# A change to a kernel

A Trainium2 kernel in raw Bass. Each change is traced through the code before it is run; then its result is given, and at the end why.

## The inputs

From the reference program:

~~~python
kernel_name = 'mk_adj_ffn_d1_adj_r2_86e5a4'
~~~

The reference program's inputs, by name, type and shape:

~~~text
x: float32 [512, 128]
adj: int32 [512, 512]
L0_gnn_h_neigh: float32 [512, 128]
L0_gnn_Wq: float32 [128, 128]
L0_gnn_bq: float32 [128]
L0_gnn_Wk: float32 [128, 128]
L0_gnn_bk: float32 [128]
L0_gnn_Wv: float32 [128, 128]
L0_gnn_bv: float32 [128]
L0_gnn_Wo: float32 [128, 128]
L0_gnn_bo: float32 [128]
L0_gnn_E: float32 [2, 128]
L0_ffn_Wr: float32 [128, 8]
L0_ffn_br: float32 [8]
L0_ffn_ln_g: float32 [8, 128]
L0_ffn_ln_b: float32 [8, 128]
L0_ffn_W1: float32 [8, 128, 512]
L0_ffn_b1: float32 [8, 512]
L0_ffn_W2: float32 [8, 512, 128]
L0_ffn_b2: float32 [8, 128]
~~~

## The kernel

This version passes the check below.

~~~python
from contextlib import ExitStack
import concourse.bass as bass
from concourse import mybir
ALU = mybir.AluOpType
ACT = mybir.ActivationFunctionType
F32 = mybir.dt.float32
F32R = mybir.dt.float32r
BF16 = mybir.dt.bfloat16
I32 = mybir.dt.int32
U32 = mybir.dt.uint32
P = 128
EPS = 1e-5
MASKED = -1e9
LOWEST_MAX = -1e8
TINY = 1e-30
HEAD_ROWS = 32
PARTS = 2
def gnn_ffn_kernel(nc, x, adj, h_neigh, Wq, bq, Wk, bk, Wv, bv, Wo, bo, E, Wr, br, ln_g, ln_b, W1, b1, W2, b2, out):
    T, D = x.shape
    N = h_neigh.shape[0]
    NE, _, F = W1.shape
    NT, NI, FC = T // P, N // P, F // P
    DH = 16
    H = D // DH
    G = 4
    NG = H // G
    HT = 2
    NHALF = NT // HT
    TOK = HT * P
    NU = NHALF * NG
    KROWS = 96
    MAXROW = 4 * DH
    WARM0, WARM1, WARM2 = 6, 0, 0
    assert D == P and N == 512 and T == 512 and H == 8
    NS_U = HT * G
    NIP = NI // 2
    NX_U = NIP * G
    LEAD = NS_U + 6
    NP_RING = 2 * G
    NXE_RING = 3
    NH_RING = 8
    HALF_E = NE * FC
    C_E1, C_BK, C_BQ, NEARLY = 0, 1, 2, 3
    C_B1, C_G, C_B = NEARLY, NEARLY + NE * FC, NEARLY + NE * FC + NE
    NROWS = NE * FC + 2 * NE
    with ExitStack() as ctx:
        def sb(name, shape, dt):
            return ctx.enter_context(nc.sbuf_tensor(name, shape, dt))
        def sem(name):
            return ctx.enter_context(nc.semaphore(name))
        bank = [ctx.enter_context(nc.psum_tensor(f"bank{i}", [P, 512], F32)) for i in range(8)]
        S_BANK, X_BANK, O_BANK, MISC = [0, 1], [2, 3, 4], [5, 6], 7
        x_sb = sb("x_sb", [P, NT, D], F32)
        adj_sb = sb("adj_sb", [P, NT, N], I32)
        hn_sb = sb("hn_sb", [P, NI, D], F32)
        w_sb = sb("w_sb", [P, 3, D], F32)
        wo_sb = sb("wo_sb", [P, D], F32)
        row_e1 = sb("row_e1", [1, D], F32)
        rows_qk = sb("rows_qk", [2, D], F32)
        rows = sb("rows", [NROWS, D], F32)
        bv_bc = sb("bv_bc", [P, D], F32)
        bo_bc = sb("bo_bc", [P, D], F32)
        br_bc = sb("br_bc", [P, NE], F32)
        wr_sb = sb("wr_sb", [P, NE], F32)
        b2_sb = sb("b2_sb", [NE, D], F32)
        w1_sb = sb("w1_sb", [P, NE, F], F32)
        w2_sb = sb("w2_sb", [P, NE, FC, D], F32)
        ident = sb("ident", [P, P], F32)
        identb = sb("identb", [P, P], BF16)
        pick_q = sb("pick_q", [P, PARTS, H, MAXROW], F32R)
        pick_k = sb("pick_k", [P, PARTS, H, MAXROW], F32R)
        warm = sb("warm", [P, 512], BF16)
        scrap = sb("scrap", [P, 1], F32)
        half_pow = sb("half_pow", [P, NT], F32)
        euler = sb("euler", [P, HT], F32)
        expert_no = sb("expert_no", [P, NE], F32)
        stats = sb("stats", [P, NT, 6], F32)
        mv = sb("mv", [P, NT, 2], F32)
        var_eps = sb("var_eps", [P, NT], F32)
        rstd = sb("rstd", [P, NT], F32)
        xn1 = sb("xn1", [P, NT, D], F32)
        xb = sb("xb", [P, NT, D], F32)
        xn1T = sb("xn1T", [P, T], F32)
        wT = sb("wT", [P, 4, D], F32)
        cols = sb("cols", [P, NEARLY + NROWS], F32)
        msgT = sb("msgT", [P, N], F32)
        q_full = sb("q_full", [P, TOK], F32)
        q_part = sb("q_part", [P, PARTS, T], F32R)
        k_part = sb("k_part", [P, PARTS, N], F32R)
        QA = sb("QA", [KROWS, H, T], F32R)
        KA = sb("KA", [KROWS, H, N], F32R)
        Va = sb("Va", [P, NI, H, HEAD_ROWS], F32)
        maskb = sb("maskb", [P, NT, N], BF16)
        maskT = sb("maskT", [P, NI, T], BF16)
        junk = sb("junk", [P, 2, N], BF16)
        mx = sb("mx", [P, NU, NS_U], F32)
        nmax = sb("nmax", [P, NU, NS_U], F32)
        nmax_part = sb("nmax_part", [P, NU, HT, PARTS, G], F32R)
        nmaxT = sb("nmaxT", [PARTS * G, NU, TOK], F32)
        PT = sb("PT", [P, NP_RING, 512], F32)
        O_sb = sb("O_sb", [P, NU, TOK], F32)
        den = sb("den", [P, NU, HT * G], F32)
        rden = sb("rden", [P, NU, HT * G], F32)
        o_nat = sb("o_nat", [P, NHALF, HT, H, DH], F32)
        o_natT = sb("o_natT", [P, NHALF, TOK], F32)
        x2 = sb("x2", [P, NT, D], F32)
        stats2 = sb("stats2", [P, NT, 6], F32)
        mv2 = sb("mv2", [P, NT, 2], F32)
        vw = sb("vw", [P, NT, 2], F32)
        rvw = sb("rvw", [P, NT, 2], F32)
        sw = sb("sw", [P, NT], F32)
        sdb = sb("sdb", [P, NT], F32)
        xn2 = sb("xn2", [P, NT, D], F32)
        xn2T = sb("xn2T", [P, NHALF, TOK], F32)
        logits = sb("logits", [P, NT, NE], F32)
        top = sb("top", [P, NT, 8], F32)
        top_at = sb("top_at", [P, NT, 8], U32)
        top_no = sb("top_no", [P, NT, 2], F32)
        gap = sb("gap", [P, NT], F32)
        egap = sb("egap", [P, NT], F32)
        dgap = sb("dgap", [P, NT], F32)
        wtop = sb("wtop", [P, NT, 2], F32)
        wfirst = sb("wfirst", [P, NT, NE], F32)
        wsecond = sb("wsecond", [P, NT, NE], F32)
        wexp = sb("wexp", [P, NT, NE], F32)
        wexpT = sb("wexpT", [NE, NHALF, TOK], F32)
        w1_part = sb("w1_part", [P, NE, PARTS, F], F32R)
        xe = sb("xe", [P, NXE_RING, TOK], F32)
        k_full = xe[:, 0:N // TOK, :].rearrange("p a n -> p (a n)")
        xe_part = sb("xe_part", [P, NXE_RING, PARTS, TOK], F32R)
        hid = PT[:, :, 0:TOK]
        acc = sb("acc", [P, 2, NT, D], F32)
        in_hn, in_wo, in_rows, in_bc, in_adj = (sem(n) for n in ("in_hn", "in_wo", "in_rows", "in_bc", "in_adj"))
        in_x = [sem(f"in_x_{half}") for half in range(NHALF)]
        in_e1, in_bias_rows, in_wk, in_wq, in_wv = (sem(n) for n in ("in_e1", "in_bias_rows", "in_wk", "in_wq", "in_wv"))
        e1_ready, cols_early_ready, early_done = sem("e1_ready"), sem("cols_early_ready"), sem("early_done")
        wq_done, wk_done, wv_done, wqT_ready, wkT_ready, wvT_ready, khi_ready = (
            sem(n) for n in ("wq_done", "wk_done", "wv_done", "wqT_ready", "wkT_ready", "wvT_ready", "khi_ready"))
        va_const_ready, expert_no_ready, warm_ready, half_pow_ready = (
            sem(n) for n in ("va_const_ready", "expert_no_ready", "warm_ready", "half_pow_ready"))
        in_adj2, in_bc2 = sem("in_adj2"), sem("in_bc2")
        in_small, in_w1, in_w2 = sem("in_small"), [sem(f"in_w1_{e}") for e in range(NE)], [sem(f"in_w2_{e}") for e in range(NE)]
        ident_ready, pick_zero, pick_ready, const_ready, pool_step = sem("ident_ready"), sem("pick_zero"), sem("pick_ready"), sem("const_ready"), sem("pool_step")
        dve_step, act_step = sem("dve_step"), sem("act_step")
        var1_ready, rstd1_ready, xn1_ready, xn1T_ready = sem("var1_ready"), sem("rstd1_ready"), sem("xn1_ready"), sem("xn1T_ready")
        xT_done, w_done, hT_done, rows_done, wo_done, q_done, k_done, v_done, mT_done = (
            sem(n) for n in ("xT_done", "w_done", "hT_done", "rows_done", "wo_done", "q_done", "k_done", "v_done", "mT_done"))
        wT_ready, cols_ready, msgT_ready, kfull_ready, qpart_ready, kpart_ready = (
            sem(n) for n in ("wT_ready", "cols_ready", "msgT_ready", "kfull_ready", "qpart_ready", "kpart_ready"))
        va_ready, maskb_ready, maskT_ready, woT_ready, xb_ready = (
            sem(n) for n in ("va_ready", "maskb_ready", "maskT_ready", "woT_ready", "xb_ready"))
        maskb2_ready = sem("maskb2_ready")
        picked, heads_ready = sem("picked"), sem("heads_ready")
        s_done, s_used = sem("s_done"), sem("s_used")
        nmax_ready, nmaxT_done, nmaxT_ready, nmax_in = sem("nmax_ready"), sem("nmaxT_done"), sem("nmaxT_ready"), sem("nmax_in")
        st_done, exp_done, pv_done, o_ready = sem("st_done"), sem("exp_done"), sem("pv_done"), sem("o_ready")
        oT_done, onat_ready, onatT_done, onatT_ready, proj_done, x2_ready = (
            sem(n) for n in ("oT_done", "onat_ready", "onatT_done", "onatT_ready", "proj_done", "x2_ready"))
        vw_ready, rvw_ready, xn2_ready, xn2T_done, xn2T_ready = (
            sem(n) for n in ("vw_ready", "rvw_ready", "xn2_ready", "xn2T_done", "xn2T_ready"))
        logits_done, gap_ready, egap_ready, wexp_ready, wexpT_done, wexpT_ready, b2_done, acc0_ready, logits_used = (
            sem(n) for n in ("logits_done", "gap_ready", "egap_ready", "wexp_ready", "wexpT_done", "wexpT_ready", "b2_done", "acc0_ready", "logits_used"))
        oT_used = sem("oT_used")
        w1hi_ready, w1part_ready, xe_ready, f1_done, hid_ready, f2_done, y_used, stored = (
            sem(n) for n in ("w1hi_ready", "w1part_ready", "xe_ready", "f1_done", "hid_ready", "f2_done", "y_used", "stored"))
        block = ctx.enter_context(nc.Block())
        unit = [(half, g) for half in range(NHALF) for g in range(NG)]
        picks = [(what, pair) for pair in range(H // 2) for what in (0, 1)]
        picks += [(2, pair) for pair in range(H // 2)]
        PICK_BANK = [4, 6, 3]
        def tile_of(r):
            return r // 2 % HT, 2 * (r // (2 * HT)) + r % 2
        @block.sync
        def _(sp):
            sp.dma_start(x_sb[:, 0:HT, :], x[0:TOK, :].rearrange("(t p) d -> p t d", p=P)).then_inc(in_x[0], 16)
            sp.dma_start(w_sb[:, 1, :], Wk).then_inc(in_wk, 16)
            sp.dma_start(rows_qk[0:1, :], bk.rearrange("(a d) -> a d", a=1)).then_inc(in_bias_rows, 16)
            sp.dma_start(rows_qk[1:2, :], bq.rearrange("(a d) -> a d", a=1)).then_inc(in_bias_rows, 16)
            sp.dma_start(adj_sb[:, 0:HT, :], adj[0:TOK, :].rearrange("(t p) n -> p t n", p=P)).then_inc(in_adj, 16)
            sp.dma_start(w_sb[:, 2, :], Wv).then_inc(in_wv, 16)
            sp.dma_start(adj_sb[:, HT:NT, :], adj[TOK:T, :].rearrange("(t p) n -> p t n", p=P)).then_inc(in_adj2, 16)
            sp.dma_start(bv_bc[:], bv.partition_broadcast(P)).then_inc(in_bc, 16)
            sp.dma_start(wo_sb[:], Wo).then_inc(in_wo, 16)
            sp.dma_start(rows[0:NE * FC, :], b1.rearrange("e (c p) -> (e c) p", p=P)).then_inc(in_rows, 16)
            sp.dma_start(rows[NE * FC:NE * FC + NE, :], ln_g).then_inc(in_rows, 16)
            sp.dma_start(rows[NE * FC + NE:NROWS, :], ln_b).then_inc(in_rows, 16)
            for e in range(NE):
                sp.dma_start(w1_sb[:, e, :], W1[e]).then_inc(in_w1[e], 16)
            for u, (half, g) in enumerate(unit):
                sp.wait_ge(nmaxT_ready, u + 1)
                sp.dma_start(QA[MAXROW:MAXROW + PARTS, G * g:G * g + G, half * TOK:(half + 1) * TOK].bitcast(F32),
                             nmaxT[:, u, :]).then_inc(nmax_in, 16)
                if u < NE // 2:
                    for e in (2 * u, 2 * u + 1):
                        sp.dma_start(w2_sb[:, e, :, :], W2[e].rearrange("(c p) d -> p c d", p=P)).then_inc(in_w2[e], 16)
            for half in range(NHALF):
                sp.wait_ge(y_used, NE * (half + 1))
                sp.dma_start(out[half * TOK:(half + 1) * TOK, :].rearrange("(t p) d -> p t d", p=P),
                             acc[:, (NE - 1) % 2, half * HT:(half + 1) * HT, :]).then_inc(stored, 16)
            sp.wait_ge(stored, 16 * NHALF)
        @block.gpsimd
        def _(pool):
            steps = [0]
            def step(ins):
                steps[0] += 1
                ins.then_inc(pool_step, 1)
                pool.wait_ge(pool_step, steps[0])
            pool.dma_start(row_e1[:], E[1:2, :]).then_inc(in_e1, 16)
            step(pool.memset(ident[:], 0.0))
            pool.affine_select(out=ident[:], in_=ident[:], compare_op=ALU.not_equal, fill=1.0, base=0,
                               pattern=[[-1, P]], channel_multiplier=1).then_inc(ident_ready, 1)
            pool.memset(half_pow[:], -0.5)
            step(pool.memset(euler[:], 2.718281828459045))
            def rest_rows(dst, value):
                rest[0] += 1
                pool.memset(dst.bitcast(F32), value).then_inc(const_ready, 1)
            def first_rstd(half):
                pool.wait_ge(const_ready, rest[0])
                pool.wait_ge(var1_ready, half + 1)
                pool.tensor_tensor(rstd[:, half * HT:(half + 1) * HT], var_eps[:, half * HT:(half + 1) * HT],
                                   half_pow[:, 0:HT], ALU.pow).then_inc(rstd1_ready, 1)
                pool.wait_ge(rstd1_ready, half + 1)
            rest = [0]
            rest_rows(QA[MAXROW:KROWS, 0:G, 0:TOK], 0.0)
            first_rstd(0)
            rest_rows(KA[MAXROW:KROWS, 0:G, :], 1.0)
            first_rstd(1)
            rest_rows(QA[MAXROW:KROWS, G:H, 0:TOK], 0.0)
            rest_rows(KA[MAXROW:KROWS, G:H, :], 1.0)
            pool.wait_ge(const_ready, rest[0])
            step(pool.memset(identb[:], 0.0))
            pool.affine_select(out=identb[:], in_=identb[:], compare_op=ALU.not_equal, fill=1.0, base=0,
                               pattern=[[-1, P]], channel_multiplier=1).then_inc(ident_ready, 1)
            step(pool.memset(Va[:], 0.0))
            pool.memset(Va[:, :, :, DH:DH + 1], 1.0).then_inc(va_const_ready, 1)
            pool.wait_ge(va_const_ready, 1)
            rest_rows(QA[MAXROW:KROWS, :, TOK:T], 0.0)
            pool.wait_ge(const_ready, rest[0])
            pool.wait_ge(in_adj2, 16)
            for t in range(HT, NT):
                pool.tensor_scalar(maskb[:, t, :], adj_sb[:, t, :], 0.0, MASKED, ALU.is_equal, ALU.mult).then_inc(maskb2_ready, 1)
            pool.iota(expert_no[:], pattern=[[1, NE]], base=0, channel_multiplier=0,
                      allow_small_or_imprecise_dtypes=True).then_inc(expert_no_ready, 1)
            pool.dma_start(bo_bc[:], bo.partition_broadcast(P)).then_inc(in_bc2, 16)
            pool.dma_start(br_bc[:], br.partition_broadcast(P)).then_inc(in_bc2, 16)
            pool.dma_start(wr_sb[:], Wr).then_inc(in_small, 16)
            pool.dma_start(b2_sb[:], b2).then_inc(in_small, 16)
            pool.wait_ge(in_bc2, 32)
            for t in range(NT):
                last = pool.tensor_tensor(xb[:, t, :], x_sb[:, t, :], bo_bc[:], ALU.add)
            last.then_inc(xb_ready, 1)
            def w1_rest(e):
                pool.wait_ge(w1hi_ready, e + 1)
                pool.tensor_tensor(w1_part[:, e, 1, :], w1_sb[:, e, :], w1_part[:, e, 0, :].bitcast(F32),
                                   ALU.subtract).then_inc(w1part_ready, 1)
            for e in range(NE // 2):
                w1_rest(e)
            for half in range(NHALF):
                ts = slice(half * HT, (half + 1) * HT)
                pool.wait_ge(vw_ready, half + 1)
                pool.tensor_tensor(rvw[:, ts, :].rearrange("p t k -> p (t k)"), vw[:, ts, :].rearrange("p t k -> p (t k)"),
                                   half_pow[:], ALU.pow).then_inc(rvw_ready, 1)
                pool.wait_ge(gap_ready, half + 1)
                pool.tensor_tensor(egap[:, ts], euler[:], gap[:, ts], ALU.pow).then_inc(egap_ready, 1)
                if half == 0:
                    for e in range(NE // 2, NE):
                        w1_rest(e)
        @block.tensor
        def _(pe):
            misc_uses = [(cols_early_ready, 1)]
            def keep_warm(times):
                for _ in range(times):
                    pe.matmul(bank[5][:], warm[:, 0:P], warm[:], start=True, stop=True)
            pe.wait_ge(warm_ready, 1)
            keep_warm(WARM0)
            pe.wait_ge(ident_ready, 1)
            pe.wait_ge(in_hn, 16)
            for i in range(NI):
                last = pe.transpose(bank[2][:, i * P:(i + 1) * P], hn_sb[:, i, :], ident[:])
            last.then_inc(hT_done, 1)
            pe.wait_ge(in_e1, 16)
            pe.transpose(bank[MISC][:, C_E1:C_E1 + 1], row_e1[:], ident[0:1, 0:1]).then_inc(early_done, 1)
            pe.wait_ge(in_wk, 16)
            pe.transpose(bank[1][:, P:2 * P], w_sb[:, 1, :], ident[:]).then_inc(wk_done, 1)
            pe.wait_ge(in_wq, 16)
            pe.transpose(bank[6][:, 0:P], w_sb[:, 0, :], ident[:]).then_inc(wq_done, 1)
            def transpose_xn1(half):
                pe.wait_ge(xn1_ready, half + 1)
                if half == 1:
                    pe.wait_ge(msgT_ready, 1)
                for k in range(HT):
                    last = pe.transpose(bank[(0, 2)[half]][:, k * P:(k + 1) * P], xn1[:, half * HT + k, :], ident[:])
                last.then_inc(xT_done, 1)
            def project_q(half):
                pe.wait_ge(xn1T_ready, half + 1)
                pe.wait_ge(wqT_ready, 1)
                b = bank[(3, 2)[half]][:, half * TOK:(half + 1) * TOK]
                pe.matmul(b, wT[:, 0, :], xn1T[:, half * TOK:(half + 1) * TOK], start=True, stop=True).then_inc(q_done, 1)
            def transpose_wv():
                pe.wait_ge(in_wv, 16)
                pe.wait_ge(wqT_ready, 1)
                pe.transpose(bank[6][:, 0:P], w_sb[:, 2, :], ident[:]).then_inc(wv_done, 1)
            def project_v():
                pe.wait_ge(wvT_ready, 1)
                for i in range(NI):
                    last = pe.matmul(bank[5][:, i * P:(i + 1) * P], msgT[:, i * P:(i + 1) * P], wT[:, 2, :], start=True, stop=True)
                last.then_inc(v_done, 1)
            transpose_xn1(0)
            pe.wait_ge(in_bias_rows, 32)
            pe.wait_ge(e1_ready, 1)
            pe.transpose(bank[MISC][:, C_BK:C_BQ + 1], rows_qk[:], ident[0:2, 0:2]).then_inc(early_done, 1)
            pe.wait_ge(wkT_ready, 1)
            pe.wait_ge(msgT_ready, 1)
            pe.matmul(bank[4][:], wT[:, 1, :], msgT[:], start=True, stop=True).then_inc(k_done, 1)
            project_q(0)
            transpose_wv()
            keep_warm(WARM1)
            def pick(n):
                what, pair = picks[n]
                half = max(what - 1, 0)
                at = slice(0, N) if what == 0 else slice(half * TOK, (half + 1) * TOK)
                src, pick_w = (k_part, pick_k) if what == 0 else (q_part, pick_q)
                if what == 0:
                    pe.wait_ge(kpart_ready, 1)
                else:
                    pe.wait_ge(qpart_ready, half + 1)
                pe.wait_ge(pick_ready, 2 * PARTS)
                if n == 1:
                    pe.wait_ge(wvT_ready, 1)
                if n >= len(PICK_BANK):
                    pe.wait_ge(heads_ready, 2 * (n - len(PICK_BANK) + 1))
                b = bank[PICK_BANK[n % len(PICK_BANK)]]
                for part in range(PARTS):
                    last = pe.matmul(b[:, at], pick_w[:, part, 2 * pair:2 * pair + 2, :].rearrange("p a r -> p (a r)"),
                                     src[:, part, at], start=(part == 0), stop=(part == PARTS - 1))
                last.then_inc(picked, 1)
            def score(n):
                u, r = n // NS_U, n % NS_U
                half, g = unit[u]
                t, j = tile_of(r)
                t += half * HT
                if n == NS_U:
                    pe.wait_ge(const_ready, 4)
                if n == NG * NS_U:
                    pe.wait_ge(const_ready, 5)
                if t % HT == 0:
                    pe.wait_ge(heads_ready, 2 * picks.index((1 + half, (G * g + j) // 2)) + 1 + j % 2)
                if n >= 2:
                    pe.wait_ge(s_used, n - 1)
                pe.matmul(bank[S_BANK[n % 2]][:], QA[:, G * g + j, t * P:(t + 1) * P], KA[:, G * g + j, :],
                          start=True, stop=True).then_inc(s_done, 1)
            def transpose_maxima(u):
                pe.wait_ge(nmax_ready, u + 1)
                misc_free()
                for t in range(HT):
                    last = pe.transpose(bank[MISC][0:PARTS * G, t * P:(t + 1) * P],
                                        nmax_part[:, u, t, :, :].bitcast(F32).rearrange("p a b -> p (a b)"), ident[:])
                last.then_inc(nmaxT_done, 1)
                misc_uses.append((nmaxT_ready, u + 1))
            def misc_free():
                if misc_uses:
                    pe.wait_ge(*misc_uses[-1])
            def transposed_scores(n):
                u, r = n // NX_U, n % NX_U
                half, g = unit[u]
                ip, head = r // G, G * g + r % G
                if r == 0:
                    pe.wait_ge(nmax_in, 16 * (u + 1))
                if n == 0:
                    pe.wait_ge(heads_ready, 2 * len(picks))
                if n % (NG * NX_U) == 0:
                    pe.wait_ge(maskT_ready, half + 1)
                if n >= len(X_BANK):
                    pe.wait_ge(exp_done, n - len(X_BANK) + 1)
                b = bank[X_BANK[n % len(X_BANK)]]
                pe.matmul(b[:], identb[:], maskT[:, 2 * ip:2 * ip + 2, half * TOK:(half + 1) * TOK], start=True, stop=False)
                for k in range(2):
                    i = 2 * ip + k
                    last = pe.matmul(b[:, k * TOK:(k + 1) * TOK], KA[:, head, i * P:(i + 1) * P],
                                     QA[:, head, half * TOK:(half + 1) * TOK], start=False, stop=(k == 1))
                last.then_inc(st_done, 1)
            def weighted_values(q):
                u, ip = q // NIP, q % NIP
                half, g = unit[u]
                if q == 0:
                    pe.wait_ge(va_ready, 1)
                if ip == 0 and u >= 2:
                    pe.wait_ge(o_ready, u - 1)
                pe.wait_ge(exp_done, G * (q + 1))
                for k in range(2):
                    i = 2 * ip + k
                    for j in range(G):
                        last = pe.matmul(bank[O_BANK[u % 2]][HEAD_ROWS * j:HEAD_ROWS * (j + 1), 0:TOK],
                                         Va[:, i, G * g + j, :], PT[:, (G * q + j) % NP_RING, k * TOK:(k + 1) * TOK],
                                         start=(i == 0), stop=(i == NI - 1), skip_group_check=True)
                last.then_inc(pv_done, 1)
            def transpose_output(u):
                pe.wait_ge(o_ready, u + 1)
                misc_free()
                for t in range(HT):
                    last = pe.transpose(bank[MISC][:, t * P:(t + 1) * P], O_sb[:, u, t * P:(t + 1) * P], ident[:])
                last.then_inc(oT_done, 1)
                misc_uses.append((onat_ready, u + 1))
            def transpose_normalised(half):
                misc_free()
                for t in range(HT):
                    last = pe.transpose(bank[MISC][:, t * P:(t + 1) * P],
                                        o_nat[:, half, t, :, :].rearrange("p h d -> p (h d)"), ident[:])
                last.then_inc(onatT_done, 1)
                misc_uses.append((onatT_ready, half + 1))
            def project(half):
                misc_free()
                for t in range(HT):
                    last = pe.matmul(bank[MISC][:, t * P:(t + 1) * P], o_natT[:, half, t * P:(t + 1) * P], wT[:, 3, :],
                                     start=True, stop=True)
                last.then_inc(proj_done, 1)
                misc_uses.append((x2_ready, half + 1))
            def transpose_xn2(half):
                pe.wait_ge(xn2_ready, half + 1)
                misc_free()
                for t in range(HT):
                    last = pe.transpose(bank[MISC][:, t * P:(t + 1) * P], xn2[:, half * HT + t, :], ident[:])
                last.then_inc(xn2T_done, 1)
                misc_uses.append((xn2T_ready, half + 1))
            def route(half):
                pe.wait_ge(in_small, 32)
                misc_free()
                for t in range(HT):
                    last = pe.matmul(bank[MISC][:, t * NE:(t + 1) * NE], xn2T[:, half, t * P:(t + 1) * P], wr_sb[:],
                                     start=True, stop=True)
                last.then_inc(logits_done, 1)
                misc_uses.append((logits_used, half + 1))
            def transpose_weights(half):
                pe.wait_ge(wexp_ready, half + 1)
                misc_free()
                for t in range(HT):
                    last = pe.transpose(bank[MISC][0:NE, t * P:(t + 1) * P], wexp[:, half * HT + t, :], ident[:])
                last.then_inc(wexpT_done, 1)
                misc_uses.append((wexpT_ready, half + 1))
            def output_bias(half):
                misc_free()
                for t in range(HT):
                    last = pe.matmul(bank[MISC][:, t * P:(t + 1) * P], wexpT[:, half, t * P:(t + 1) * P], b2_sb[:],
                                     start=True, stop=True)
                last.then_inc(b2_done, 1)
                misc_uses.append((acc0_ready, half + 1))
            def hidden(n):
                half, e, c = n // HALF_E, n % HALF_E // FC, n % FC
                if c == 0:
                    pe.wait_ge(xe_ready, n // FC + 1)
                    pe.wait_ge(w1part_ready, e + 1)
                if n < len(X_BANK):
                    pe.wait_ge(exp_done, NU * NX_U - len(X_BANK) + n + 1)
                else:
                    pe.wait_ge(hid_ready, n - len(X_BANK) + 1)
                b, z = bank[X_BANK[(NU * NX_U + n) % len(X_BANK)]], (n // FC) % NXE_RING
                w = w1_part[:, e, :, c * P:(c + 1) * P]
                pe.matmul(b[:, 0:TOK], w[:, 0, :], xe_part[:, z, 0, :], start=True, stop=False)
                pe.matmul(b[:, 0:TOK], w[:, 0, :], xe_part[:, z, 1, :], start=False, stop=False)
                pe.matmul(b[:, 0:TOK], w[:, 1, :], xe_part[:, z, 0, :], start=False, stop=True).then_inc(f1_done, 1)
            def expert_out(n):
                e, c, m = n % HALF_E // FC, n % FC, n // FC
                if n < FC:
                    pe.wait_ge(s_used, NU * NS_U)
                if c == 0:
                    pe.wait_ge(in_w2[e], 16)
                    if m >= 2:
                        pe.wait_ge(y_used, m - 1)
                pe.wait_ge(hid_ready, n + 1)
                for t in range(HT):
                    last = pe.matmul(bank[S_BANK[m % 2]][:, t * P:(t + 1) * P], hid[:, n % NH_RING, t * P:(t + 1) * P],
                                     w2_sb[:, e, c, :], start=(c == 0 and t == 0), stop=(c == FC - 1 and t == HT - 1),
                                     skip_group_check=True)
                last.then_inc(f2_done, 1)
            def transpose_masks(half):
                pe.wait_ge(ident_ready, 2)
                if half == 0:
                    pe.wait_ge(maskb_ready, HT)
                else:
                    pe.wait_ge(maskb2_ready, HT)
                misc_free()
                b = bank[MISC][:].bitcast(BF16)
                for i in range(NI):
                    for k in range(HT):
                        last = pe.transpose(b[:, i * TOK + k * P:i * TOK + (k + 1) * P],
                                            maskb[:, half * HT + k, i * P:(i + 1) * P], identb[:])
                last.then_inc(mT_done, 1)
                misc_uses.append((maskT_ready, half + 1))
            pick(0)
            pick(1)
            keep_warm(WARM2)
            pe.wait_ge(const_ready, 2)
            for n in range(NS_U):
                score(n)
                if n < H - 2:
                    pick(n + 2)
            project_v()
            transpose_xn1(1)
            transpose_masks(0)
            project_q(1)
            pe.wait_ge(in_rows, 16 * 3)
            pe.wait_ge(in_wo, 16)
            misc_free()
            pe.transpose(bank[MISC][:, 0:NROWS], rows[:], ident[0:NROWS, 0:NROWS])
            pe.transpose(bank[MISC][:, P:2 * P], wo_sb[:], ident[:]).then_inc(rows_done, 1)
            misc_uses.append((woT_ready, 1))
            for n in range(NS_U, NS_U + 2):
                score(n)
            transpose_maxima(0)
            for n in range(NS_U, len(picks)):
                pick(n)
            for n in range(NS_U + 2, LEAD):
                score(n)
            late = {5: lambda: transpose_masks(1), 13: lambda: transpose_output(0), 21: lambda: transpose_output(1),
                    23: lambda: transpose_normalised(0), 25: lambda: project(0), 27: lambda: transpose_output(2),
                    29: lambda: transpose_xn2(0), 31: lambda: route(0)}
            for n in range(NU * NX_U):
                transposed_scores(n)
                if n + LEAD < NU * NS_U:
                    score(n + LEAD)
                if n % NX_U == 3 and n // NX_U + 1 < NU:
                    transpose_maxima(n // NX_U + 1)
                if n % G == 1 and n >= G + 1:
                    weighted_values(n // G - 1)
                if n in late:
                    late[n]()
            tail = {1: lambda: weighted_values(NU * NIP - 1), 3: lambda: transpose_output(3),
                    6: lambda: transpose_weights(0), 8: lambda: output_bias(0),
                    10: lambda: transpose_normalised(1), 12: lambda: project(1), 17: lambda: transpose_xn2(1),
                    19: lambda: route(1), 25: lambda: transpose_weights(1), 27: lambda: output_bias(1)}
            for n in range(NHALF * HALF_E + FC):
                if n < NHALF * HALF_E:
                    hidden(n)
                if n >= FC:
                    expert_out(n - FC)
                if n in tail:
                    tail[n]()
        @block.scalar
        def _(act):
            steps = [0]
            act.dma_start(hn_sb[:], h_neigh.rearrange("(i p) d -> p i d", p=P)).then_inc(in_hn, 16)
            act.dma_start(w_sb[:, 0, :], Wq).then_inc(in_wq, 16)
            act.dma_start(x_sb[:, HT:NT, :], x[TOK:T, :].rearrange("(t p) d -> p t d", p=P)).then_inc(in_x[1], 16)
            act.wait_ge(warm_ready, 1)
            act.activation(scrap[:], warm[:, 0:1], ACT.Exp)
            act.wait_ge(early_done, 1)
            act.activation(cols[:, C_E1:C_E1 + 1], bank[MISC][:, C_E1:C_E1 + 1], ACT.Copy).then_inc(e1_ready, 1)
            act.wait_ge(e1_ready, 1)
            act.wait_ge(hT_done, 1)
            act.activation(msgT[:], bank[2][:], ACT.Identity, bias=cols[:, C_E1:C_E1 + 1]).then_inc(msgT_ready, 1)
            act.wait_ge(wk_done, 1)
            act.activation(wT[:, 1, :], bank[1][:, P:2 * P], ACT.Copy).then_inc(wkT_ready, 1)
            act.wait_ge(early_done, 2)
            act.activation(cols[:, C_BK:C_BQ + 1], bank[MISC][:, C_BK:C_BQ + 1], ACT.Copy).then_inc(cols_early_ready, 1)
            act.wait_ge(cols_early_ready, 1)
            act.wait_ge(k_done, 1)
            act.activation(k_part[:, 0, :], bank[4][:], ACT.Identity, bias=cols[:, C_BK:C_BK + 1]).then_inc(khi_ready, 1)
            act.activation(k_full[:], bank[4][:], ACT.Identity, bias=cols[:, C_BK:C_BK + 1]).then_inc(kfull_ready, 1)
            act.wait_ge(wv_done, 1)
            act.activation(wT[:, 2, :], bank[6][:, 0:P], ACT.Copy).then_inc(wvT_ready, 1)
            def heads(n):
                what, pair = picks[n]
                at = slice(0, N) if what == 0 else slice((what - 1) * TOK, what * TOK)
                act.wait_ge(picked, n + 1)
                for a in range(2):
                    act.activation((QA if what else KA)[0:MAXROW, 2 * pair + a, at],
                                   bank[PICK_BANK[n % len(PICK_BANK)]][64 * a:64 * (a + 1), at], ACT.Copy).then_inc(heads_ready, 1)
            for n in range(H):
                heads(n)
            act.wait_ge(xT_done, 2)
            act.activation(xn1T[:, TOK:T], bank[2][:, 0:TOK], ACT.Copy).then_inc(xn1T_ready, 1)
            def masks(half):
                act.wait_ge(mT_done, half + 1)
                act.activation(maskT[:, :, half * TOK:(half + 1) * TOK], bank[MISC][:].bitcast(BF16).rearrange("p (i t) -> p i t", i=NI),
                               ACT.Copy).then_inc(maskT_ready, 1)
            masks(0)
            act.wait_ge(rows_done, 1)
            act.activation(cols[:, NEARLY:NEARLY + NROWS], bank[MISC][:, 0:NROWS], ACT.Copy).then_inc(cols_ready, 1)
            act.activation(wT[:, 3, :], bank[MISC][:, P:2 * P], ACT.Copy).then_inc(woT_ready, 1)
            act.wait_ge(cols_ready, 1)
            def maxima(u):
                act.wait_ge(nmaxT_done, u + 1)
                act.activation(nmaxT[:, u, :], bank[MISC][0:PARTS * G, 0:TOK], ACT.Copy).then_inc(nmaxT_ready, 1)
            def exponential(n):
                act.wait_ge(st_done, n + 1)
                if n >= NP_RING:
                    act.wait_ge(pv_done, n // G - 1)
                act.activation(PT[:, n % NP_RING, :], bank[X_BANK[n % len(X_BANK)]][:], ACT.Exp).then_inc(exp_done, 1)
            def output(u):
                act.wait_ge(pv_done, NIP * (u + 1))
                act.activation(O_sb[:, u, :], bank[O_BANK[u % 2]][:, 0:TOK], ACT.Copy).then_inc(o_ready, 1)
            def w1_rounded(e):
                act.wait_ge(in_w1[e], 16)
                act.activation(w1_part[:, e, 0, :], w1_sb[:, e, :], ACT.Copy).then_inc(w1hi_ready, 1)
            def from_misc(done, dst, ready, half, rows_=P):
                act.wait_ge(done, half + 1)
                act.activation(dst, bank[MISC][0:rows_, 0:TOK], ACT.Copy).then_inc(ready, 1)
            maxima(0)
            for n in range(H, len(picks)):
                heads(n)
            for n in range(NU * NX_U):
                exponential(n)
                if n == 5:
                    masks(1)
                if n % NX_U == 3 and n // NX_U + 1 < NU:
                    maxima(n // NX_U + 1)
                if n % NX_U == 1 and n > NX_U:
                    output(n // NX_U - 1)
                if n % 2 == 0 and 2 <= n < 2 + 2 * NE:
                    w1_rounded(n // 2 - 1)
                if n == 23:
                    from_misc(onatT_done, o_natT[:, 0, :], onatT_ready, 0)
                if n == 29:
                    from_misc(xn2T_done, xn2T[:, 0, :], xn2T_ready, 0)
            for n in range(NHALF * HALF_E):
                act.wait_ge(f1_done, n + 1)
                if n >= NH_RING:
                    act.wait_ge(f2_done, n - NH_RING + 1)
                act.activation(hid[:, n % NH_RING, :], bank[X_BANK[(NU * NX_U + n) % len(X_BANK)]][:, 0:TOK], ACT.Gelu,
                               bias=cols[:, C_B1 + n % HALF_E:C_B1 + n % HALF_E + 1]).then_inc(hid_ready, 1)
                if n == 1:
                    output(NU - 1)
                if n == 6:
                    from_misc(wexpT_done, wexpT[:, 0, :], wexpT_ready, 0, NE)
                if n == 10:
                    from_misc(onatT_done, o_natT[:, 1, :], onatT_ready, 1)
                if n == 17:
                    from_misc(xn2T_done, xn2T[:, 1, :], xn2T_ready, 1)
                if n == 25:
                    from_misc(wexpT_done, wexpT[:, 1, :], wexpT_ready, 1, NE)
        @block.vector
        def _(dve):
            steps = [0]
            def step(ins):
                steps[0] += 1
                ins.then_inc(dve_step, 1)
                dve.wait_ge(dve_step, steps[0])
            def first_norm(half):
                ts = range(half * HT, (half + 1) * HT)
                dve.wait_ge(in_x[half], 16)
                for t in ts:
                    last = dve.bn_stats(stats[:, t, :], x_sb[:, t, :])
                step(last)
                for t in ts:
                    last = dve.bn_aggr(mv[:, t, :], stats[:, t, :])
                step(last)
                dve.tensor_scalar(var_eps[:, half * HT:(half + 1) * HT], mv[:, half * HT:(half + 1) * HT, 1], EPS, None,
                                  ALU.add).then_inc(var1_ready, 1)
            def first_norm_b(half):
                dve.wait_ge(rstd1_ready, half + 1)
                for t in range(half * HT, (half + 1) * HT):
                    last = dve.tensor_scalar(xn1[:, t, :], x_sb[:, t, :], mv[:, t, 0:1], rstd[:, t:t + 1], ALU.subtract, ALU.mult)
                last.then_inc(xn1_ready, 1)
            def queries(half):
                at = slice(half * TOK, (half + 1) * TOK)
                dve.wait_ge(q_done, half + 1)
                step(dve.tensor_scalar(q_full[:], bank[(3, 2)[half]][:, at], cols[:, C_BQ:C_BQ + 1], float(DH) ** -0.5,
                                       ALU.add, ALU.mult))
                step(dve.tensor_copy(q_part[:, 0, at], q_full[:]))
                dve.tensor_tensor(q_part[:, 1, at], q_full[:], q_part[:, 0, at].bitcast(F32), ALU.subtract).then_inc(qpart_ready, 1)
            dve.memset(warm[:], 0.0).then_inc(warm_ready, 1)
            dve.memset(pick_q[:].bitcast(F32), 0.0).then_inc(pick_zero, 1)
            dve.memset(pick_k[:].bitcast(F32), 0.0).then_inc(pick_zero, 1)
            first_norm(0)
            dve.wait_ge(pick_zero, 2)
            dve.wait_ge(ident_ready, 1)
            head_rows = ident[:].rearrange("p (h d) -> p h d", d=DH).unsqueeze(2).broadcast_to([P, H, 2, DH])
            for part in range(PARTS):
                q_cols = pick_q[:, part, :, :].rearrange("p h (c r d) -> p h c r d", c=2, d=DH)[:, :, part, :, :]
                k_cols = pick_k[:, part, :, :].rearrange("p h (r c d) -> p h r c d", c=2, d=DH)[:, :, :, part, :]
                dve.tensor_copy(q_cols, head_rows).then_inc(pick_ready, 1)
                dve.tensor_copy(k_cols, head_rows).then_inc(pick_ready, 1)
            first_norm_b(0)
            dve.wait_ge(wq_done, 1)
            dve.tensor_copy(wT[:, 0, :], bank[6][:, 0:P]).then_inc(wqT_ready, 1)
            dve.wait_ge(xT_done, 1)
            dve.tensor_copy(xn1T[:, 0:TOK], bank[0][:, 0:TOK]).then_inc(xn1T_ready, 1)
            first_norm(1)
            dve.wait_ge(cols_early_ready, 1)
            queries(0)
            dve.wait_ge(khi_ready, 1)
            dve.wait_ge(kfull_ready, 1)
            dve.tensor_tensor(k_part[:, 1, :], k_full[:], k_part[:, 0, :].bitcast(F32), ALU.subtract).then_inc(kpart_ready, 1)
            dve.wait_ge(in_adj, 16)
            for t in range(HT):
                dve.tensor_scalar(maskb[:, t, :], adj_sb[:, t, :], 0.0, MASKED, ALU.is_equal, ALU.mult).then_inc(maskb_ready, 1)
            first_norm_b(1)
            def values():
                dve.wait_ge(v_done, 1)
                dve.wait_ge(in_bc, 16)
                dve.wait_ge(va_const_ready, 1)
                for i in range(NI):
                    last = dve.tensor_tensor(Va[:, i, :, 0:DH], bank[5][:, i * P:(i + 1) * P].rearrange("p (h d) -> p h d", d=DH),
                                             bv_bc[:].rearrange("p (h d) -> p h d", d=DH), ALU.add)
                last.then_inc(va_ready, 1)
            def maximum(n):
                u, r = n // NS_U, n % NS_U
                t, j = tile_of(r)
                if n == 0:
                    dve.wait_ge(maskb_ready, HT)
                if n == NG * NS_U:
                    dve.wait_ge(maskb2_ready, HT)
                dve.wait_ge(s_done, n + 1)
                dve.tensor_tensor_reduce(out=junk[:, n % 2, :], in0=bank[S_BANK[n % 2]][:],
                                         in1=maskb[:, unit[u][0] * HT + t, :], scale=1.0, scalar=-3e38,
                                         op0=ALU.add, op1=ALU.max, accum_out=mx[:, u, t * G + j:t * G + j + 1]).then_inc(s_used, 1)
            def negative_maxima(u):
                dve.wait_ge(s_used, NS_U * (u + 1))
                nm = nmax[:, u, :].rearrange("p (t j) -> p t j", j=G)
                step(dve.tensor_scalar(nmax[:, u, :], mx[:, u, :], LOWEST_MAX, -1.0, ALU.max, ALU.mult))
                step(dve.tensor_copy(nmax_part[:, u, :, 0, :], nm))
                dve.tensor_tensor(nmax_part[:, u, :, 1, :], nm, nmax_part[:, u, :, 0, :].bitcast(F32),
                                  ALU.subtract).then_inc(nmax_ready, 1)
            def normalise(u):
                half, g = unit[u]
                dve.wait_ge(oT_done, u + 1)
                o = bank[MISC][:, 0:TOK].rearrange("p (t j r) -> p t j r", t=HT, j=G)
                d = den[:, u, :].rearrange("p (t j) -> p t j", j=G)
                step(dve.tensor_scalar(d, o[:, :, :, DH], TINY, None, ALU.max))
                step(dve.reciprocal(rden[:, u, :], den[:, u, :]))
                for t in range(HT):
                    r = rden[:, u, t * G:(t + 1) * G].unsqueeze(2).broadcast_to([P, G, DH])
                    last = dve.tensor_tensor(o_nat[:, half, t, G * g:G * g + G, :], o[:, t, :, 0:DH], r, ALU.mult)
                last.then_inc(onat_ready, 1)
            def second_norms(half):
                ts = slice(half * HT, (half + 1) * HT)
                dve.wait_ge(proj_done, half + 1)
                dve.wait_ge(xb_ready, 1)
                dve.tensor_tensor(x2[:, ts, :], bank[MISC][:, 0:TOK].rearrange("p (t d) -> p t d", d=D), xb[:, ts, :],
                                  ALU.add).then_inc(x2_ready, 1)
                dve.wait_ge(x2_ready, half + 1)
                for t in range(half * HT, (half + 1) * HT):
                    last = dve.bn_stats(stats2[:, t, :], x2[:, t, :])
                step(last)
                for t in range(half * HT, (half + 1) * HT):
                    last = dve.bn_aggr(mv2[:, t, :], stats2[:, t, :])
                step(last)
                dve.tensor_scalar(vw[:, ts, 0], mv2[:, ts, 1], EPS, None, ALU.add)
                dve.tensor_scalar(vw[:, ts, 1], mv2[:, ts, 1], 1.0 + EPS, EPS * EPS, ALU.mult, ALU.add).then_inc(vw_ready, 1)
            def second_norms_b(half):
                ts = slice(half * HT, (half + 1) * HT)
                dve.wait_ge(rvw_ready, half + 1)
                for t in range(half * HT, (half + 1) * HT):
                    last = dve.tensor_scalar(xn2[:, t, :], x2[:, t, :], mv2[:, t, 0:1], rvw[:, t, 1:2], ALU.subtract, ALU.mult)
                last.then_inc(xn2_ready, 1)
                step(dve.tensor_tensor(sw[:, ts], vw[:, ts, 1], rvw[:, ts, 1], ALU.mult))
                step(dve.tensor_tensor(sdb[:, ts], sw[:, ts], rvw[:, ts, 0], ALU.mult))
            def router(half):
                ts, tiles = slice(half * HT, (half + 1) * HT), range(half * HT, (half + 1) * HT)
                dve.wait_ge(in_bc2, 32)
                dve.wait_ge(logits_done, half + 1)
                for t in tiles:
                    k = t - half * HT
                    last = dve.scalar_tensor_tensor(out=logits[:, t, :], in0=bank[MISC][:, k * NE:(k + 1) * NE],
                                                    scalar=sdb[:, t:t + 1], in1=br_bc[:], op0=ALU.mult, op1=ALU.add)
                last.then_inc(logits_used, 1)
                dve.wait_ge(logits_used, half + 1)
                for t in tiles:
                    last = dve.max(top[:, t, :], logits[:, t, :])
                step(last)
                dve.tensor_tensor(gap[:, ts], top[:, ts, 1], top[:, ts, 0], ALU.subtract).then_inc(gap_ready, 1)
                for t in tiles:
                    last = dve.max_index(top_at[:, t, :], top[:, t, :], logits[:, t, :])
                step(last)
                dve.tensor_copy(top_no[:, ts, :], top_at[:, ts, 0:2])
            def router_b(half):
                ts, tiles = slice(half * HT, (half + 1) * HT), range(half * HT, (half + 1) * HT)
                dve.wait_ge(egap_ready, half + 1)
                step(dve.tensor_scalar(dgap[:, ts], egap[:, ts], 1.0, None, ALU.add))
                step(dve.reciprocal(wtop[:, ts, 0], dgap[:, ts]))
                step(dve.tensor_tensor(wtop[:, ts, 1], wtop[:, ts, 0], egap[:, ts], ALU.mult))
                dve.wait_ge(expert_no_ready, 1)
                for t in tiles:
                    dve.tensor_scalar(wfirst[:, t, :], expert_no[:], top_no[:, t, 0:1], wtop[:, t, 0:1], ALU.is_equal, ALU.mult)
                    last = dve.tensor_scalar(wsecond[:, t, :], expert_no[:], top_no[:, t, 1:2], wtop[:, t, 1:2], ALU.is_equal, ALU.mult)
                step(last)
                dve.tensor_tensor(wexp[:, ts, :], wfirst[:, ts, :], wsecond[:, ts, :], ALU.add).then_inc(wexp_ready, 1)
            def start_sum(half):
                ts = slice(half * HT, (half + 1) * HT)
                dve.wait_ge(b2_done, half + 1)
                dve.tensor_tensor(acc[:, 1, ts, :], bank[MISC][:, 0:TOK].rearrange("p (t d) -> p t d", d=D), x2[:, ts, :],
                                  ALU.add).then_inc(acc0_ready, 1)
                dve.wait_ge(acc0_ready, half + 1)
            def expert_in(m):
                half, e = m // NE, m % NE
                if e == 0:
                    dve.wait_ge(cols_ready, 1)
                    dve.wait_ge(xn2T_ready, half + 1)
                if m >= NXE_RING:
                    dve.wait_ge(f1_done, FC * (m - NXE_RING + 1))
                z = m % NXE_RING
                step(dve.tensor_scalar(xe[:, z, :], xn2T[:, half, :], cols[:, C_G + e:C_G + e + 1], cols[:, C_B + e:C_B + e + 1],
                                       ALU.mult, ALU.add))
                step(dve.tensor_copy(xe_part[:, z, 0, :], xe[:, z, :]))
                dve.tensor_tensor(xe_part[:, z, 1, :], xe[:, z, :], xe_part[:, z, 0, :].bitcast(F32), ALU.subtract).then_inc(xe_ready, 1)
            def add_expert(m):
                half, e = m // NE, m % NE
                if e == 0:
                    dve.wait_ge(wexp_ready, half + 1)
                dve.wait_ge(f2_done, FC * (m + 1))
                for k in range(HT):
                    t = half * HT + k
                    last = dve.scalar_tensor_tensor(out=acc[:, e % 2, t, :], in0=bank[S_BANK[m % 2]][:, k * P:(k + 1) * P],
                                                    scalar=wexp[:, t, e:e + 1], in1=acc[:, 1 - e % 2, t, :],
                                                    op0=ALU.mult, op1=ALU.add)
                last.then_inc(y_used, 1)
                dve.wait_ge(y_used, m + 1)
            for n in range(NU * NS_U):
                maximum(n)
                if n % NS_U == NS_U - 1:
                    negative_maxima(n // NS_U)
                if n == NS_U - 1:
                    queries(1)
                if n == NS_U + 1:
                    values()
                if n == LEAD + 13:
                    normalise(0)
            normalise(1)
            second_norms(0)
            normalise(2)
            second_norms_b(0)
            expert_in(0)
            expert_in(1)
            router(0)
            expert_in(2)
            router_b(0)
            normalise(3)
            start_sum(0)
            for m in range(NHALF * NE):
                if m + NXE_RING < NHALF * NE:
                    expert_in(m + NXE_RING)
                add_expert(m)
                if m == 1:
                    second_norms(1)
                if m == 2:
                    second_norms_b(1)
                if m == 3:
                    router(1)
                if m == 4:
                    router_b(1)
                if m == 5:
                    start_sum(1)
_INS = ['x', 'adj', 'L0_gnn_h_neigh', 'L0_gnn_Wq', 'L0_gnn_bq', 'L0_gnn_Wk', 'L0_gnn_bk', 'L0_gnn_Wv', 'L0_gnn_bv',
        'L0_gnn_Wo', 'L0_gnn_bo', 'L0_gnn_E', 'L0_ffn_Wr', 'L0_ffn_br', 'L0_ffn_ln_g', 'L0_ffn_ln_b', 'L0_ffn_W1',
        'L0_ffn_b1', 'L0_ffn_W2', 'L0_ffn_b2']
_OUTS = [((512, 128), 'float32')]
def kernel(**inputs):
    import numpy as _np
    import concourse.bacc as _bacc
    from concourse import mybir as _mybir
    from concourse.bass_utils import run_bass_kernel_spmd as _run
    nc = _bacc.Bacc("TRN2", target_bir_lowering=False, num_devices=1)
    arrays, args = {}, []
    for name in _INS:
        a = _np.ascontiguousarray(inputs[name])
        arrays[f"in_{name}_dram"] = a
        args.append(nc.dram_tensor(f"in_{name}_dram", a.shape, _mybir.dt.from_np(a.dtype), kind="ExternalInput").ap())
    for i, (shape, dtype) in enumerate(_OUTS):
        dt = _mybir.dt.from_np(_np.dtype(dtype))
        args.append(nc.dram_tensor(f"out_{i}_dram", shape, dt, kind="ExternalOutput").ap())
    gnn_ffn_kernel(nc, *args)
    r = _run(nc, [arrays], core_ids=[0])
    got = tuple(r.results[0][f"out_{i}_dram"] for i in range(len(_OUTS)))
    return got[0]
~~~

## The check

Each version is built for the chip and then run in the instruction-level simulator with its race detector on. The run must end, and the outputs must be finite and agree with the reference within bounds. A version can fail by a data race, a semaphore race, a deadlock, NaN or inf, wrong values, a read of memory that it has not written, or a refusal by the build. The simulator fills memory that was never written with NaN and refuses most reads of bytes that still belong to an earlier tile.

## Change 1, to the kernel above

~~~diff
--- before.py
+++ after.py
@@ -30,7 +30,7 @@
     NU = NHALF * NG
     KROWS = 96
     MAXROW = 4 * DH
-    WARM0, WARM1, WARM2 = 6, 0, 0
+    WARM0, WARM1, WARM2, WARM3 = 7, 3, 1, 5
     assert D == P and N == 512 and T == 512 and H == 8
     NS_U = HT * G
     NIP = NI // 2
@@ -165,7 +165,7 @@
             sem(n) for n in ("w1hi_ready", "w1part_ready", "xe_ready", "f1_done", "hid_ready", "f2_done", "y_used", "stored"))
         block = ctx.enter_context(nc.Block())
         unit = [(half, g) for half in range(NHALF) for g in range(NG)]
-        picks = [(what, pair) for pair in range(H // 2) for what in (0, 1)]
+        picks = [(what, pair) for pair in range(H // 2) for what in (1, 0)]
         picks += [(2, pair) for pair in range(H // 2)]
         PICK_BANK = [4, 6, 3]
         def tile_of(r):
@@ -270,7 +270,7 @@
             misc_uses = [(cols_early_ready, 1)]
             def keep_warm(times):
                 for _ in range(times):
-                    pe.matmul(bank[5][:], warm[:, 0:P], warm[:], start=True, stop=True)
+                    pe.matmul(bank[2][:], warm[:, 0:P], warm[:], start=True, stop=True)
             pe.wait_ge(warm_ready, 1)
             keep_warm(WARM0)
             pe.wait_ge(ident_ready, 1)
@@ -315,6 +315,8 @@
             project_q(0)
             transpose_wv()
             keep_warm(WARM1)
+            project_v()
+            keep_warm(WARM2)
             def pick(n):
                 what, pair = picks[n]
                 half = max(what - 1, 0)
@@ -325,8 +327,6 @@
                 else:
                     pe.wait_ge(qpart_ready, half + 1)
                 pe.wait_ge(pick_ready, 2 * PARTS)
-                if n == 1:
-                    pe.wait_ge(wvT_ready, 1)
                 if n >= len(PICK_BANK):
                     pe.wait_ge(heads_ready, 2 * (n - len(PICK_BANK) + 1))
                 b = bank[PICK_BANK[n % len(PICK_BANK)]]
@@ -488,15 +488,16 @@
                 misc_uses.append((maskT_ready, half + 1))
             pick(0)
             pick(1)
-            keep_warm(WARM2)
+            keep_warm(WARM3)
             pe.wait_ge(const_ready, 2)
             for n in range(NS_U):
                 score(n)
                 if n < H - 2:
                     pick(n + 2)
-            project_v()
-            transpose_xn1(1)
-            transpose_masks(0)
+                if n == 3:
+                    transpose_xn1(1)
+                if n == 5:
+                    transpose_masks(0)
             project_q(1)
             pe.wait_ge(in_rows, 16 * 3)
             pe.wait_ge(in_wo, 16)
@@ -565,14 +566,15 @@
                 for a in range(2):
                     act.activation((QA if what else KA)[0:MAXROW, 2 * pair + a, at],
                                    bank[PICK_BANK[n % len(PICK_BANK)]][64 * a:64 * (a + 1), at], ACT.Copy).then_inc(heads_ready, 1)
-            for n in range(H):
-                heads(n)
-            act.wait_ge(xT_done, 2)
-            act.activation(xn1T[:, TOK:T], bank[2][:, 0:TOK], ACT.Copy).then_inc(xn1T_ready, 1)
             def masks(half):
                 act.wait_ge(mT_done, half + 1)
                 act.activation(maskT[:, :, half * TOK:(half + 1) * TOK], bank[MISC][:].bitcast(BF16).rearrange("p (i t) -> p i t", i=NI),
                                ACT.Copy).then_inc(maskT_ready, 1)
+            for n in range(H):
+                heads(n)
+                if n == 5:
+                    act.wait_ge(xT_done, 2)
+                    act.activation(xn1T[:, TOK:T], bank[2][:, 0:TOK], ACT.Copy).then_inc(xn1T_ready, 1)
             masks(0)
             act.wait_ge(rows_done, 1)
             act.activation(cols[:, NEARLY:NEARLY + NROWS], bank[MISC][:, 0:NROWS], ACT.Copy).then_inc(cols_ready, 1)
~~~

### Trace

1. The hunks, in order.
 - Constants: WARM0/1/2 go from 6/0/0 to 7/3/1, and WARM3 = 5 is new.
 - `picks`: the inner order (0, 1) becomes (1, 0), so each query pick precedes the key pick of its pair. This touches banks 4/6/3, QA, KA, `picked` and `heads_ready`.
 - `keep_warm`: writes bank 2 instead of bank 5.
 - `project_v()` moves ahead of the picks (bank 5, `v_done`), followed by keep_warm(1).
 - `pick`: loses `if n == 1: pe.wait_ge(wvT_ready, 1)`.
 - Lead loop: keep_warm(5) runs before it. `transpose_xn1(1)` moves to n == 3 (bank 2) and `transpose_masks(0)` to n == 5 (bank 7).
 - Scalar: the xn1T copy moves inside the heads loop after n == 5, and `masks` is defined earlier.

2. Warm matmuls on bank 2. The first seven precede the `hn_sb` transposes into bank 2 on the same engine; the Trainium skill's tensor page says matmuls start and complete in program order. The later ones come after `pe.wait_ge(msgT_ready, 1)`, which precedes the key projection, and msgT is the scalar read of bank 2. No reader of bank 2 is outstanding. The next reader needs `xT_done` 2, which comes after all warm matmuls. Closed.

3. The earlier `project_v`. Its reads are `msgT` (msgT_ready already waited), `wT[:, 2]` (waits wvT_ready), and its output is bank 5. Bank 5 no longer has warm writes. Its next writer is `weighted_values`, unit 0, which waits `va_ready`, and `va_ready` follows `values()` reading bank 5. Closed by that wait.

4. The removed wvT wait guarded bank 6, which scalar reads for wT[:, 2] and pick(1) overwrites. `project_v()` now runs before pick(0) and contains `pe.wait_ge(wvT_ready, 1)`, so PE program order covers it.

5. Does bank 4 lose its guard? It holds the key projection, read by scalar twice (khi, kfull). Pick(0) used to be a key pick waiting `kpart_ready`, which waited for both reads. Now pick(0) is (1, 0) and waits `qpart_ready`, which says nothing about kfull. However, the scalar copy that raises `wvT_ready` is issued after the kfull read on the same strict FIFO queue, and PE waited for it in `project_v`. This rests on scalar order, which the skill's PSUM page states as FIFO. It is a weaker link than before, but not the clear fault.

6. Pick(2) is (1, 1) in bank 3, where project_q(0) left its columns. `queries(0)` reads them before raising `qpart_ready`, which pick(2) waits for. Closed.

7. The scores under the new order. New indices: picks[0] = (1,0) query pair 0, [1] = (0,0) key pair 0, [2] = (1,1), [3] = (0,1), [4] = (1,2), [5] = (0,2), [6] = (1,3), [7] = (0,3). Each `heads(n)` raises `heads_ready` by 2, so heads 0 and 1 of KA are complete at counts 3 and 4. The wait in `score` is `heads_ready, 2 * picks.index((1 + half, (G * g + j) // 2)) + 1 + j % 2`.
 - score(0): t = 0, j = 0, index 0, wait ≥ 1.
 - score(1): tile_of(1) = (0, 1), wait ≥ 2.
 - In the old order the index was 1, so the waits were ≥ 3 and ≥ 4, with the key copies at counts 1 and 2 already included.

8. Does another wait close it? score(0) reads `KA[:, 0, :]`, all 96 rows, while rows 0:64 of head 0 are written by scalar in heads(1), which waits `picked` ≥ 2. Before score(0), PE passes pick(0), pick(1) (n < 3, no heads wait), keep_warm(5), and `const_ready` ≥ 2. const_ready covers only rows 64:96 from gpsimd. Neither pick's `qpart_ready` or `kpart_ready` concerns KA. The five warm matmuls only spend time. Nothing orders the KA write with this read.

9. Later trips. Before score(1), pick(2) still has no heads wait, so KA head 1 (count 4) is open against a wait of 2. score(2) repeats head 0 with t = 1 and skips the wait; pick(3) waited only for 2, below 3, so that read is open too. score(4) is j = 2, pair 1, wait ≥ 5, after pick(5) waited ≥ 6; KA head 2 arrives at count 7, still open. For n ≥ 8, the `misc_free` before the `rows` transpose waits `maskT_ready`, which follows heads(7) on scalar, so all eight picks are covered. Half 1 picks lie after every key pick.

10. Moved pieces and hangs. At n == 3, pick(5) is issued before transpose_xn1(1), and scalar waits for xT_done after heads(5): consistent. `xn1_ready` 2 comes from `first_norm_b(1)` ahead of the maxima, needing only gpsimd's second rstd. At n == 5, `misc_free` waits `cols_early_ready`, and maskb is produced before the maxima. Scalar's masks(0) follows heads(7), which needs pick(7), issued before the transposes. project_q(1) waits xn1T_ready 2, after scalar read bank 2. No cycle appears.

11. Weighing. The certain fault is the missing order between scalar's writes of KA rows 0:64 and PE's reads in score(0), score(1) and neighbours. On some schedules the read could instead meet unwritten bytes and NaN. The five warm matmuls after pick(1) give the two 512-wide copies time, so a late read of good data with no ordering is the likelier picture. The forecast is a data race on KA.

Verdict before the run: it fails with a data race (chance of passing: 4 in 100).

### Result

The version failed with a data race.

~~~text
RaceCondition: Single-core race (core 0)
READ(KA) without proper synchronization with prior op WRITE(KA) which is Activation instruction #14, but this READ is only synchronized with Activation instructions through #12.
Prior Instruction I-1209 : ACT Activation wait:S[picked]>=2 out=[dt.float32r@KA_set:[[4096, 64], [1, 512]]] in=[dt.float32@bank6_set:[[512, 64], [1, 512]], 0, 1, 0] func=ActivationFunctionType.Copy  update:S[heads_ready]++1
Current Instruction I-226 :  PE Matmult wait:S[heads_ready]>=1 out=[dt.float32@bank0_set:[[512, 128], [1, 512]]] in=[dt.float32r@KA_set:[[4096, 96], [1, 512]], dt.float32r@QA_set:[[4096, 96], [1, 128]]] start_tensor_calc=True stop_tensor_calc=True tile_size=(128, 128) tile_position=(0, 0)  update:S[s_done]++1
~~~

## Trying a fix

Steps 7 and 8 found this fault: the PE Matmult I-226 is `score(0)` with `heads_ready` >= 1, covering Activation #12, while I-1209, Activation #14, writes KA head 0. Every half-0 wait needs the later of its two picks, which also mends step 9's reads.

~~~diff
--- before.py
+++ after.py
@@ -345,5 +345,6 @@
                     pe.wait_ge(const_ready, 5)
                 if t % HT == 0:
-                    pe.wait_ge(heads_ready, 2 * picks.index((1 + half, (G * g + j) // 2)) + 1 + j % 2)
+                    pair = (G * g + j) // 2
+                    pe.wait_ge(heads_ready, 2 * max(picks.index((0, pair)), picks.index((1 + half, pair))) + 1 + j % 2)
                 if n >= 2:
                     pe.wait_ge(s_used, n - 1)
~~~

The waits of `score(0)` and `score(1)` become 3 and 4, those of `score(4)` and `score(5)` 7 and 8. Each count includes the key copy and the earlier query copy. The picks that supply them are issued beforehand: pick(1) before the loop, pick(3) at n == 1, so no cycle arises. Half 1 keeps its larger indices. The remaining risk is a hidden fault in the moved projection, transposes or bank 4 order, all of which trace as ordered. Chance of passing: 91 in 100.

The patched version passed the check.

The run confirms that with `max` over the two picks the whole version passes, hidden risks included; the patched version was not run on a chip. The patch cures the fault: the scores now start after the KA copies whose data they read. It gives up only that early start and keeps every hunk of the change, none of them tested alone. The try says too much in "Every half-0 wait needs the later of its two picks": the wait for 8 in `pick(6)` already covered `score(5)`, and the `maskT_ready` wait covered the scores from n = 8 on, so the higher threshold is needed for `score(0)`, `score(1)` and `score(4)`, and through the first of these for `score(2)`. Restoring `(0, 1)` in `picks` would also mend it, but undoes the new pick order.

## Why change 1 failed

The deciding rule, from the code and the message: a semaphore wait covers only the increments it counts and what is ordered before them. In the old `picks` the key pick stood before its query pick, so a threshold computed from the query index also counted the KA copies. A chip is exposed too: the Trainium skill's architecture page calls unsynchronised access by independent engines a real hazard, though the failing schedule was not run on one.

The trace in hindsight. Steps 7 and 8 decided it, and their counts hold. The recounts in step 9 hold as well, though the message names only the first pair. Step 10 is false in "needing only gpsimd's second rstd": `first_norm_b(1)` also stands behind Vector's waits on `q_done`, `cols_early_ready`, `khi_ready`, `kfull_ready` and `in_adj`; all are met before the loop needs it, so no hang follows. The patched version settles step 5's doubt about bank 4 for the checker, with the moved `project_v` and the dropped wait left in place.

To carry over. When a list's order is changed and a wait's threshold is computed from one entry's index, recount the increments for every buffer the guarded instruction reads or writes, here both QA and KA, since the old order may have covered the second one silently.
